# A change to a kernel

A Trainium2 kernel in Tile for eight cores. Each change is traced through the code before it is run; then its result is given, and at the end why.

## The inputs

From the reference program:

~~~python
kernel_name = 'mk_xattn_ffn_d2_seqx_r4_c0152f'
~~~

The reference program's inputs, by name, type and shape, before any split over the cores:

~~~text
x: bfloat16 [32, 128, 1024]
ctx_4096: bfloat16 [32, 128, 1024]
L0_xattn_Wq: bfloat16 [64, 128]
L0_xattn_bq: bfloat16 [64]
L0_xattn_Wk: bfloat16 [64, 128]
L0_xattn_bk: bfloat16 [64]
L0_xattn_Wv: bfloat16 [128, 128]
L0_xattn_bv: bfloat16 [128]
L0_ffn_weight: bfloat16 [1024, 1024]
L0_ffn_bias: bfloat16 [1024]
L0_ffn_gate_w: bfloat16 [8, 1024]
L0_ffn_in_channel_scale: bfloat16 [8, 1024]
L0_ffn_out_channel_scale: bfloat16 [8, 1024]
L1_xattn_Wq: bfloat16 [1024, 1024]
L1_xattn_bq: bfloat16 [1024]
L1_xattn_Wk: bfloat16 [1024, 1024]
L1_xattn_bk: bfloat16 [1024]
L1_ffn_A: bfloat16 [8, 16, 1024]
L1_ffn_B: bfloat16 [8, 1024, 16]
L1_ffn_Wr: bfloat16 [8, 1024]
L1_ffn_br: bfloat16 [8]
~~~

## The kernel

This version passes the check below.

~~~python
import concourse.bass as bass
import concourse.tile as tile
from concourse import mybir
from concourse.masks import make_identity
BF = mybir.dt.bfloat16
F32 = mybir.dt.float32
ALU = mybir.AluOpType
ACT = mybir.ActivationFunctionType
AX = mybir.AxisListType
PSUM = bass.MemoryType.PSUM
CORES = ("core_a", "core_b", "hbm")
NB = 4
GROUPS = [list(range(8))]
SHIFT = 50.0
def input_shard_spec():
    return {
        "x": (CORES, None, None),
        "ctx_4096": (CORES, None, None),
        "L0_ffn_weight": (CORES, None),
        "L0_ffn_gate_w": (None, CORES),
        "L1_xattn_Wk": (None, CORES),
        "L1_ffn_A": (None, None, CORES),
        "L1_ffn_B": (None, CORES, None),
        "L1_ffn_Wr": (None, CORES),
    }
def kernel(tc, ins, outs):
    nc = tc.nc
    out = outs[0]
    V, S, G, T = nc.vector, nc.scalar, nc.gpsimd, nc.tensor
    with (
        tc.sbuf_pool(name="const", bufs=1) as cp,
        tc.sbuf_pool(name="work", bufs=2) as wp,
        tc.tile_pool(name="psb", bufs=2, space=PSUM) as pb,
        tc.tile_pool(name="psa", bufs=2, space=PSUM) as pa,
        tc.tile_pool(name="pst", bufs=2, space=PSUM) as pt,
    ):
        def big():
            return pb.tile([128, 1024], F32, name="big", tag="big")
        def acc(n):
            return pa.tile([128, n], F32, name="acc", tag="acc")
        def trp(shape):
            return pt.tile(shape, BF, name="trp", tag="trp")
        ident = cp.tile([128, 128], BF, name="ident")
        make_identity(nc, ident[:])
        mhalf = cp.tile([128, 1], F32, name="mhalf")
        G.memset(mhalf[:], -0.5)
        wqk0 = cp.tile([64, 260], BF, name="wqk0")
        x_sb, c_sb = [], []
        for b in range(NB):
            x_sb.append(cp.tile([128, 1024], BF, name=f"x{b}"))
            c_sb.append(cp.tile([128, 1024], BF, name=f"c{b}"))
        nc.sync.dma_start(out=c_sb[0][:], in_=ins["ctx_4096"][0, :, :])
        nc.scalar.dma_start(out=wqk0[:, 130:258], in_=ins["L0_xattn_Wk"][:, :])
        nc.sync.dma_start(out=wqk0[:, 0:128], in_=ins["L0_xattn_Wq"][:, :])
        nc.scalar.dma_start(out=x_sb[0][:], in_=ins["x"][0, :, :])
        nc.sync.dma_start(out=wqk0[:, 128:129], in_=ins["L0_xattn_bq"][:].rearrange("(p o) -> p o", o=1))
        wv = cp.tile([128, 128], BF, name="wv")
        nc.sync.dma_start(out=wv[:], in_=ins["L0_xattn_Wv"][:, :])
        wsh = wp.tile([128, 1024], BF, name="osb", tag="osb")
        nc.sync.dma_start(out=wsh[:], in_=ins["L0_ffn_weight"][:, :])
        wk1 = cp.tile([128, 8, 128], BF, name="wk1")
        nc.sync.dma_start(out=wk1[:], in_=ins["L1_xattn_Wk"][:, :].rearrange("(d p) y -> p d y", p=128))
        nc.sync.dma_start(out=c_sb[1][:], in_=ins["ctx_4096"][1, :, :])
        nc.sync.dma_start(out=x_sb[1][:], in_=ins["x"][1, :, :])
        wq1 = wp.tile([128, 8, 1024], BF, name="P", tag="P", bufs=3)
        for h in range(2):
            nc.sync.dma_start(
                out=wq1[:, h * 4:(h + 1) * 4, :],
                in_=ins["L1_xattn_Wq"][h * 512:(h + 1) * 512, :].rearrange("(d p) x -> p d x", p=128),
            )
        for b in range(2, NB):
            nc.sync.dma_start(out=c_sb[b][:], in_=ins["ctx_4096"][b, :, :])
            nc.sync.dma_start(out=x_sb[b][:], in_=ins["x"][b, :, :])
        ash = cp.tile([128, 128], BF, name="ash")
        nc.gpsimd.dma_start(out=ash[:], in_=ins["L1_ffn_A"][:, :, :].rearrange("h r d -> (h r) d"))
        bsh = cp.tile([128, 8, 16], BF, name="bsh")
        nc.gpsimd.dma_start(out=bsh[:], in_=ins["L1_ffn_B"][:, :, :].rearrange("h o r -> o h r"))
        gws = cp.tile([128, 128], BF, name="gws")
        V.memset(gws[:], 0.0)
        nc.gpsimd.dma_start(out=gws[0:8, :], in_=ins["L1_ffn_Wr"][:, :])
        nc.gpsimd.dma_start(out=gws[8:16, :], in_=ins["L0_ffn_gate_w"][:, :])
        bq8 = cp.tile([128, 128], BF, name="bq8")
        V.memset(bq8[:], 0.0)
        nc.gpsimd.dma_start(out=bq8[0:8, :], in_=ins["L1_xattn_bq"][:].rearrange("(a p) -> a p", p=128))
        bv = cp.tile([128, 1], BF, name="bv")
        nc.gpsimd.dma_start(out=bv[:], in_=ins["L0_xattn_bv"][:].rearrange("(p o) -> p o", o=1))
        ics = cp.tile([128, 1024], BF, name="ics")
        ocs = cp.tile([128, 1024], BF, name="ocs")
        V.memset(ics[:], 0.0)
        V.memset(ocs[:], 0.0)
        nc.gpsimd.dma_start(out=ics[0:8, :], in_=ins["L0_ffn_in_channel_scale"][:, :])
        nc.gpsimd.dma_start(out=ocs[0:8, :], in_=ins["L0_ffn_out_channel_scale"][:, :])
        fbias = cp.tile([128, 1024], BF, name="fbias")
        nc.gpsimd.dma_start(
            out=fbias[:],
            in_=ins["L0_ffn_bias"][:].rearrange("(o n) -> o n", o=1).broadcast_to([128, 1024]))
        br = cp.tile([128, 8], BF, name="br")
        nc.gpsimd.dma_start(
            out=br[:], in_=ins["L1_ffn_br"][:].rearrange("(o n) -> o n", o=1).broadcast_to([128, 8]))
        ps = acc(129)
        T.matmul(ps[:, 0:128], wqk0[:, 0:128], wqk0[:, 130:258], start=True, stop=True)
        T.matmul(ps[:, 128:129], wqk0[:, 130:258], wqk0[:, 128:129], start=True, stop=True)
        a0 = cp.tile([128, 128], BF, name="a0")
        V.tensor_copy(a0[:], ps[:, 0:128])
        w0 = cp.tile([128, 1], F32, name="w0")
        V.tensor_copy(w0[:], ps[:, 128:129])
        nshift = cp.tile([128, 1], F32, name="nshift")
        V.memset(nshift[:], -SHIFT)
        tp = trp([128, 128])
        T.transpose(tp[:], wv[:], ident[:])
        wvt = cp.tile([128, 128], BF, name="wvt")
        V.tensor_copy(wvt[:], tp[:])
        def rstd(var, scale):
            ve = wp.tile([128, 2], F32, name="ve", tag="ve", bufs=4)
            G.tensor_scalar(ve[:, 0:1], var, scale, 1e-5, op0=ALU.mult, op1=ALU.add)
            G.tensor_tensor(ve[:, 1:2], ve[:, 0:1], mhalf[:], ALU.pow)
            return ve[:, 1:2]
        def ln_apply(src, mean, rs):
            o = wp.tile([128, 1024], BF, name="lnx", tag="lnx", bufs=3)
            V.tensor_scalar(o[:], src[:], mean, rs, op0=ALU.subtract, op1=ALU.mult)
            return o
        def ln_full(src):
            st = wp.tile([128, 2, 6], F32, name="st", tag="st", bufs=4)
            V.bn_stats(st[:, 0, :], src[:, 0:512])
            V.bn_stats(st[:, 1, :], src[:, 512:1024])
            mv = wp.tile([128, 2], F32, name="mv", tag="mv", bufs=4)
            V.bn_aggr(mv[:], st[:])
            return ln_apply(src, mv[:, 0:1], rstd(mv[:, 1:2], 1.0))
        def ln_sum(src, ssum):
            m = wp.tile([128, 3], F32, name="mm", tag="mm", bufs=4)
            V.tensor_scalar(m[:, 0:1], ssum, 1.0 / 1024.0, None, op0=ALU.mult)
            V.tensor_scalar(m[:, 1:2], ssum, -1.0 / 1024.0, None, op0=ALU.mult)
            sq = wp.tile([128, 1024], BF, name="sq", tag="sq", bufs=1)
            S.activation(sq[:], src[:], ACT.Square, bias=m[:, 1:2], accum_out=m[:, 2:3])
            return ln_apply(src, m[:, 0:1], rstd(m[:, 2:3], 1.0 / 1024.0))
        W1 = 1296
        W2 = 1026
        pay1 = cp.tile([128, W1], BF, name="pay1")
        all1 = cp.tile([128, 8, W1], BF, name="all1")
        pay2 = cp.tile([128, W2], BF, name="pay2")
        all2 = cp.tile([128, 8, W2], BF, name="all2")
        bqc = cp.tile([128, 8], BF, name="bqc")
        def shard_w():
            tp = trp([128, 8, 128])
            for h in range(8):
                T.transpose(tp[:, h, :], wsh[:, h * 128:(h + 1) * 128], ident[:])
            S.activation(pay1[:, 0:1024], tp[:].rearrange("p a b -> p (a b)"), ACT.Sign)
            tp = trp([128, 4, 128])
            T.transpose(tp[:, 0, :], ash[:], ident[:])
            T.transpose(tp[:, 1, :], gws[:], ident[:])
            T.transpose(tp[:, 2, :], bsh[:].rearrange("o h r -> o (h r)"), ident[:])
            T.transpose(tp[:, 3, :], bq8[:], ident[:])
            V.tensor_copy(pay1[:, 1024:1168], tp[:, 0:2, :].rearrange("p a b -> p (a b)")[:, 0:144])
            V.tensor_copy(pay1[:, 1168:1296], tp[:, 2, :])
            V.tensor_copy(bqc[:], tp[:, 3, 0:8])
        def m_half(h):
            mp = acc(512)
            for d in range(8):
                T.matmul(mp[:], wk1[:, d, :], wq1[:, d, h * 512:(h + 1) * 512], start=(d == 0), stop=(d == 7))
            V.tensor_copy(pay2[:, h * 512:(h + 1) * 512], mp[:])
        def m_rest():
            up = acc(1)
            for d in range(8):
                T.matmul(up[:], wk1[:, d, :], bqc[:, d:d + 1], start=(d == 0), stop=(d == 7))
            V.memset(pay2[:, 1024:1026], 0.0)
            V.tensor_copy(pay2[:, 1024:1025], up[:])
            with tc.collective(replica_groups=GROUPS, shared_outs=[all1[:], all2[:]], sems=2) as cc:
                n1 = cc.remote_dma_broadcast_einops(all1[:], pay1[:], remote_sem=cc.sems[0], repeat="R p f -> S p R f")
                n2 = cc.remote_dma_broadcast_einops(all2[:], pay2[:], remote_sem=cc.sems[1], repeat="R p f -> S p R f")
                cc.wait_inc(cc.sems[0], n1, acquire=[all1[:]])
                cc.wait_inc(cc.sems[1], n2, acquire=[all2[:]])
        ct = cp.tile([128, 8, 512], BF, name="ct")
        vsb = []
        for i in range(2):
            v_ = cp.tile([128, 8, 129], BF, name=f"v{i}")
            G.memset(v_[:, :, 128:129], 1.0)
            vsb.append(v_)
        hs, Ps, x1s, ons, ops, xls = {}, {}, {}, {}, {}, {}
        def a_h(b):
            c = c_sb[b]
            gp = big()
            for h in range(2):
                T.matmul(gp[:, h * 512:(h + 1) * 512], a0[:], c[:, h * 512:(h + 1) * 512], start=True, stop=True)
            hs[b] = wp.tile([128, 1024], BF, name="h", tag="h")
            V.tensor_scalar(hs[b][:], gp[:], w0[:], None, op0=ALU.add)
            Ps[b] = wp.tile([128, 8, 1024], BF, name="P", tag="P", bufs=3)
        def a_ln(b):
            xls[b] = ln_full(x_sb[b])
        def a_v(b):
            vp = big()
            for s in range(8):
                T.matmul(vp[:, s * 128:(s + 1) * 128], xls[b][:, s * 128:(s + 1) * 128], wvt[:], start=True, stop=True)
            V.tensor_copy(vsb[b % 2][:, :, 0:128], vp[:].rearrange("p (a b) -> p a b", b=128))
        def a_r(b, s):
            rp = big()
            for h in range(2):
                T.matmul(rp[:, h * 512:(h + 1) * 512], c_sb[b][:, s * 128:(s + 1) * 128],
                         hs[b][:, h * 512:(h + 1) * 512], start=True, stop=True)
            S.activation(Ps[b][:, s, :], rp[:], ACT.Exp, bias=nshift[:])
        def a_pv(b, j):
            if j == 0:
                ons[b] = wp.tile([128, 8, 128], BF, name="on", tag="on")
            if j % 3 == 0:
                ops[b] = pa.tile([128, 3, 129], F32, name="acc", tag="acc")
            op = ops[b]
            for s in range(8):
                T.matmul(op[:, j % 3, :], Ps[b][:, s, j * 128:(j + 1) * 128], vsb[b % 2][:, s, :],
                         start=(s == 0), stop=(s == 7))
            if j % 3 == 2 or j == 7:
                n = j % 3 + 1
                j0 = j - n + 1
                rd = wp.tile([128, 3, 1], F32, name="rd", tag="rd", bufs=4)
                V.reciprocal(rd[:, 0:n, :], op[:, 0:n, 128:129])
                V.tensor_tensor(ons[b][:, j0:j0 + n, :], op[:, 0:n, 0:128],
                                rd[:, 0:n, :].broadcast_to([128, n, 128]), ALU.mult)
        def a_fin(b):
            tp = trp([128, 1024])
            for j in range(8):
                T.transpose(tp[:, j * 128:(j + 1) * 128], ons[b][:, j, :], ident[:])
            x1 = wp.tile([128, 1024], BF, name="x1", tag="x1", bufs=4)
            ss = wp.tile([128, 1], F32, name="ss1", tag="ss1", bufs=4)
            V.scalar_tensor_tensor(x1[:], tp[:], bv[:], x_sb[b][:], op0=ALU.add, op1=ALU.add, accum_out=ss[:])
            x1s[b] = (x1, ss)
        def a_ct(b):
            tp = trp([128, 8, 128])
            for j in range(8):
                T.transpose(tp[:, j, :], c_sb[b][:, j * 128:(j + 1) * 128], ident[:])
            V.tensor_copy(ct[:, :, b * 128:(b + 1) * 128], tp[:])
        ht = cp.tile([128, 8, 512], BF, name="ht")
        def a_H(xb):
            hp = acc(512)
            for y in range(8):
                T.matmul(hp[:], all2[:, y, xb * 128:(xb + 1) * 128], ct[:, y, :], start=(y == 0), stop=(y == 7))
            S.copy(ht[:, xb, :], hp[:])
        a_h(0)
        a_ln(0)
        for s in range(3):
            a_r(0, s)
        shard_w()
        a_r(0, 3)
        a_v(0)
        a_r(0, 4)
        a_h(1)
        a_ln(1)
        for s in range(5, 8):
            a_r(0, s)
        m_half(0)
        m_half(1)
        m_rest()
        for b in range(1, NB):
            for s in range(8):
                a_r(b, s)
                a_pv(b - 1, s)
                if s == 1:
                    a_v(b)
                if s == 3 and b + 1 < NB:
                    a_h(b + 1)
                    a_ln(b + 1)
                if s == 5:
                    a_ct(b - 1)
            a_fin(b - 1)
        a_ct(3)
        a_H(0)
        for j in range(8):
            a_pv(3, j)
            if j % 2 == 1 and j < 7:
                a_H(j // 2 + 1)
        a_fin(3)
        for xb in range(4, 8):
            a_H(xb)
        cup = pa.tile([128, 512], F32, name="acc", tag="acc")
        upad = wp.tile([128, 8, 128], BF, name="xs", tag="xs")
        G.memset(upad[:], 0.0)
        V.tensor_copy(upad[:, :, 0:1], all2[:, :, 1024:1025])
        for y in range(8):
            T.matmul(cup[:], upad[:, y, :], ct[:, y, :], start=(y == 0), stop=(y == 7))
        cu = cp.tile([128, 512], BF, name="cu")
        V.tensor_copy(cu[:], cup[:])
        one0 = cp.tile([128, 128], BF, name="one0")
        G.memset(one0[:], 0.0)
        G.memset(one0[0:1, :], 1.0)
        rpads = []
        for i in range(2):
            r_ = cp.tile([128, 128], BF, name=f"rpad{i}")
            G.memset(r_[:], 0.0)
            rpads.append(r_)
        def transpose_tok(src, tag):
            tp = trp([128, 8, 128])
            for j in range(8):
                T.transpose(tp[:, j, :], src[:, j * 128:(j + 1) * 128], ident[:])
            o = wp.tile([128, 8, 128], BF, name="xT", tag="xT", bufs=4)
            S.copy(o[:], tp[:])
            return o
        def softmax8(lg, width, scale, tag):
            nm = wp.tile([128, 1], F32, name="nm", tag="nm" + tag, bufs=3)
            V.tensor_reduce(nm[:], lg, axis=AX.X, op=ALU.max, negate=True)
            if scale != 1.0:
                nm2 = wp.tile([128, 1], F32, name="nm2", tag="nm2" + tag, bufs=3)
                V.tensor_scalar(nm2[:], nm[:], scale, None, op0=ALU.mult)
                nm = nm2
            e = wp.tile([128, width], BF if width > 8 else F32, name="e", tag="e" + tag, bufs=3)
            dn = wp.tile([128, 2], F32, name="dn", tag="dn" + tag, bufs=3)
            S.activation(e[:], lg, ACT.Exp, bias=nm[:], scale=scale, accum_out=dn[:, 0:1])
            V.reciprocal(dn[:, 1:2], dn[:, 0:1])
            return e, dn
        def chain(b):
            x1, ss1 = x1s[b]
            x1b = wp.tile([128, 1024], BF, name="x1b", tag="x1b")
            G.tensor_tensor(x1b[:], x1[:], fbias[:], ALU.add)
            xl = ln_sum(x1, ss1[:])
            yield
            xT = transpose_tok(xl, "f")
            yield
            lp = acc(8)
            for h in range(8):
                T.matmul(lp[:], xT[:, h, :], all1[:, h, 1160:1168], start=(h == 0), stop=(h == 7))
            e, dn = softmax8(lp[:], 8, 1.0, "g")
            rpad = rpads[b % 2]
            V.tensor_scalar(rpad[:, 0:8], e[:], dn[:, 1:2], None, op0=ALU.mult)
            yield
            tp = trp([128, 128])
            T.transpose(tp[:], rpad[:], ident[:])
            rT = wp.tile([128, 128], BF, name="rT", tag="rT")
            V.tensor_copy(rT[:], tp[:])
            yield
            ip = big()
            for h in range(8):
                T.matmul(ip[:, h * 128:(h + 1) * 128], ics[:, h * 128:(h + 1) * 128], rT[:], start=True, stop=True)
            xs = wp.tile([128, 8, 128], BF, name="xs", tag="xs")
            V.tensor_tensor(xs[:], xT[:], ip[:].rearrange("p (a b) -> p a b", b=128), ALU.mult)
            yield
            op = big()
            for h in range(2):
                T.matmul(op[:, h * 512:(h + 1) * 512], rT[:], ocs[:, h * 512:(h + 1) * 512], start=True, stop=True)
            osb = wp.tile([128, 1024], BF, name="osb", tag="osb")
            S.copy(osb[:], op[:])
            yield
            fp = big()
            for h in range(8):
                for r in range(2):
                    T.matmul(fp[:, r * 512:(r + 1) * 512], xs[:, h, :],
                             all1[:, r * 4:(r + 1) * 4, h * 128:(h + 1) * 128], start=(h == 0), stop=(h == 7))
            pr = wp.tile([128, 1024], BF, name="pr", tag="pr")
            V.tensor_tensor(pr[:], fp[:], osb[:], ALU.mult)
            x2 = wp.tile([128, 1024], BF, name="x2", tag="x2", bufs=3)
            ss2 = wp.tile([128, 1], F32, name="ss2", tag="ss2", bufs=4)
            V.scalar_tensor_tensor(x2[:], pr[:], 1.0, x1b[:], op0=ALU.mult, op1=ALU.add, accum_out=ss2[:])
            xl = ln_sum(x2, ss2[:])
            yield
            xT = transpose_tok(xl, "x")
            yield
            sp = acc(128)
            for k in range(8):
                T.matmul(sp[:], xT[:, k, :], ht[:, k, b * 128:(b + 1) * 128], start=(k == 0), stop=False)
            T.matmul(sp[:], one0[:], cu[:, b * 128:(b + 1) * 128], start=False, stop=True)
            e, dn = softmax8(sp[:], 128, 1.0 / 32.0, "x")
            yield
            tp = trp([128, 128])
            T.transpose(tp[:], e[:], ident[:])
            aT = wp.tile([128, 128], BF, name="aT", tag="aT")
            V.tensor_copy(aT[:], tp[:])
            yield
            ap_ = big()
            for h in range(2):
                T.matmul(ap_[:, h * 512:(h + 1) * 512], aT[:], c_sb[b][:, h * 512:(h + 1) * 512],
                         start=True, stop=True)
            x3 = wp.tile([128, 1024], BF, name="x3", tag="x3", bufs=3)
            ss3 = wp.tile([128, 1], F32, name="ss3", tag="ss3", bufs=4)
            V.scalar_tensor_tensor(x3[:], ap_[:], dn[:, 1:2], x2[:], op0=ALU.mult, op1=ALU.add, accum_out=ss3[:])
            xl = ln_sum(x3, ss3[:])
            yield
            xT = transpose_tok(xl, "l")
            yield
            lp = acc(136)
            for d in range(8):
                T.matmul(lp[:], xT[:, d, :], all1[:, d, 1024:1160], start=(d == 0), stop=(d == 7))
            lg = wp.tile([128, 8], F32, name="lg", tag="lg")
            V.tensor_tensor(lg[:], lp[:, 128:136], br[:], ALU.add)
            e, dn = softmax8(lg[:], 8, 1.0, "l")
            sc = wp.tile([128, 8, 1], F32, name="sc", tag="sc")
            V.tensor_scalar(sc[:, :, 0], e[:], dn[:, 1:2], 16.0, op0=ALU.mult, op1=ALU.mult)
            lo = wp.tile([128, 8, 16], BF, name="lo", tag="lo")
            V.tensor_tensor(lo[:], lp[:, 0:128].rearrange("p (e r) -> p e r", r=16),
                            sc[:].broadcast_to([128, 8, 16]), ALU.mult)
            yield
            tp = trp([128, 128])
            T.transpose(tp[:], lo[:].rearrange("p e r -> p (e r)"), ident[:])
            lT = wp.tile([128, 128], BF, name="lT", tag="lT")
            V.tensor_copy(lT[:], tp[:])
            yield
            fp = big()
            for h in range(2):
                T.matmul(fp[:, h * 512:(h + 1) * 512], lT[:], all1[:, h * 4:(h + 1) * 4, 1168:1296],
                         start=True, stop=True)
            o = wp.tile([128, 1024], BF, name="o", tag="o", bufs=2)
            V.tensor_tensor(o[:], fp[:], x3[:], ALU.add)
            send(b, o)
            yield
        def send(b, o):
            ev = wp.tile([128, 8, 1024], BF, name="P", tag="P", bufs=3)
            with tc.collective(replica_groups=GROUPS, shared_outs=[ev[:]], sems=1) as cc:
                n = cc.remote_dma_broadcast_einops(ev[:], o[:], remote_sem=cc.sems[0], repeat="R p f -> S p R f")
                cc.wait_inc(cc.sems[0], n, acquire=[ev[:]])
            nc.sync.dma_start(
                out=out[:, :, :].rearrange("(r b) p f -> p b r f", b=NB)[:, b, :, :], in_=ev[:])
        SKEW = 4
        gens = [chain(b) for b in range(NB)]
        live = [True] * NB
        step = 0
        while any(live):
            for b in range(NB):
                if live[b] and step >= b * SKEW:
                    try:
                        next(gens[b])
                    except StopIteration:
                        live[b] = False
            step += 1
~~~

## The check

Each version is built for the chip and then run in the instruction-level simulator with its race detector on. The run must end, and the outputs must be finite and agree with the reference within bounds. A version can fail by a data race, a semaphore race, a deadlock, NaN or inf, wrong values, a read of memory that it has not written, or a refusal by the build. The simulator fills memory that was never written with NaN and refuses most reads of bytes that still belong to an earlier tile. Tile gives a tile its slot at its first write; tiles of one tag take their slots in the order in which the code first writes them, while other ready work may be reordered; a deadlock over slots is found when the kernel is built.

## Change 1, to the kernel above

~~~diff
--- before.py
+++ after.py
@@ -232,53 +232,18 @@
             for y in range(8):
                 T.matmul(hp[:], all2[:, y, xb * 128:(xb + 1) * 128], ct[:, y, :], start=(y == 0), stop=(y == 7))
             S.copy(ht[:, xb, :], hp[:])
-        a_h(0)
-        a_ln(0)
-        for s in range(3):
-            a_r(0, s)
-        shard_w()
-        a_r(0, 3)
-        a_v(0)
-        a_r(0, 4)
-        a_h(1)
-        a_ln(1)
-        for s in range(5, 8):
-            a_r(0, s)
-        m_half(0)
-        m_half(1)
-        m_rest()
-        for b in range(1, NB):
-            for s in range(8):
-                a_r(b, s)
-                a_pv(b - 1, s)
-                if s == 1:
-                    a_v(b)
-                if s == 3 and b + 1 < NB:
-                    a_h(b + 1)
-                    a_ln(b + 1)
-                if s == 5:
-                    a_ct(b - 1)
-            a_fin(b - 1)
-        a_ct(3)
-        a_H(0)
-        for j in range(8):
-            a_pv(3, j)
-            if j % 2 == 1 and j < 7:
-                a_H(j // 2 + 1)
-        a_fin(3)
-        for xb in range(4, 8):
-            a_H(xb)
-        cup = pa.tile([128, 512], F32, name="acc", tag="acc")
-        upad = wp.tile([128, 8, 128], BF, name="xs", tag="xs")
-        G.memset(upad[:], 0.0)
-        V.tensor_copy(upad[:, :, 0:1], all2[:, :, 1024:1025])
-        for y in range(8):
-            T.matmul(cup[:], upad[:, y, :], ct[:, y, :], start=(y == 0), stop=(y == 7))
         cu = cp.tile([128, 512], BF, name="cu")
-        V.tensor_copy(cu[:], cup[:])
         one0 = cp.tile([128, 128], BF, name="one0")
         G.memset(one0[:], 0.0)
         G.memset(one0[0:1, :], 1.0)
+        def a_cu():
+            cup = pa.tile([128, 512], F32, name="acc", tag="acc")
+            upad = wp.tile([128, 8, 128], BF, name="xs", tag="xs")
+            G.memset(upad[:], 0.0)
+            V.tensor_copy(upad[:, :, 0:1], all2[:, :, 1024:1025])
+            for y in range(8):
+                T.matmul(cup[:], upad[:, y, :], ct[:, y, :], start=(y == 0), stop=(y == 7))
+            V.tensor_copy(cu[:], cup[:])
         rpads = []
         for i in range(2):
             r_ = cp.tile([128, 128], BF, name=f"rpad{i}")
@@ -403,15 +368,57 @@
                 cc.wait_inc(cc.sems[0], n, acquire=[ev[:]])
             nc.sync.dma_start(
                 out=out[:, :, :].rearrange("(r b) p f -> p b r f", b=NB)[:, b, :, :], in_=ev[:])
-        SKEW = 4
-        gens = [chain(b) for b in range(NB)]
-        live = [True] * NB
-        step = 0
-        while any(live):
+        gens = {}
+        def adv(b, n=1):
+            for _ in range(n):
+                if b not in gens:
+                    gens[b] = chain(b)
+                try:
+                    next(gens[b])
+                except StopIteration:
+                    return
+        a_h(0)
+        a_ln(0)
+        for s in range(3):
+            a_r(0, s)
+        shard_w()
+        a_r(0, 3)
+        a_v(0)
+        a_r(0, 4)
+        a_h(1)
+        a_ln(1)
+        for s in range(5, 8):
+            a_r(0, s)
+        m_half(0)
+        m_half(1)
+        m_rest()
+        for b in range(1, NB):
+            for s in range(8):
+                a_r(b, s)
+                a_pv(b - 1, s)
+                if s == 1:
+                    a_v(b)
+                if s == 3 and b + 1 < NB:
+                    a_h(b + 1)
+                    a_ln(b + 1)
+                if s == 5:
+                    a_ct(b - 1)
+                if b > 1:
+                    adv(b - 2)
+            a_fin(b - 1)
+        a_ct(3)
+        for j in range(8):
+            a_pv(3, j)
+            adv(2)
+            if j % 2 == 1:
+                a_H(j // 2)
+        a_fin(3)
+        a_cu()
+        for xb in range(4, 8):
+            adv(3)
+            a_H(xb)
+        for k in range(4):
+            adv(3)
+        for k in range(20):
             for b in range(NB):
-                if live[b] and step >= b * SKEW:
-                    try:
-                        next(gens[b])
-                    except StopIteration:
-                        live[b] = False
-            step += 1
+                adv(b)
~~~

### Trace

1. The diff by hunk.
 - Hunk 1 removes the driver block (`a_h(0)` through the `cup` matmuls). `cu` and `one0` stay where they were, and `cup`/`upad` move into a new `a_cu()` (tags `acc`, `xs`).
 - Hunk 2 replaces the `SKEW = 4` loop by `adv(b, n=1)`. The driver returns after `send`, with `adv(b - 2)` inside the `b` loop, `adv(2)` inside the last `j` loop, `adv(3)` around `a_H(4..7)`, four more `adv(3)`, then 20 rounds over all four chains. No shape or semaphore changes. The order of first writes changes for the tags `big`, `acc`, `trp`, `lnx`, `xT`, `xs` and others.

2. Segments of `chain`, counted at the yields:
 - 1: `x1b` and ln; 2: `xT` f; 3: `lp`, `rpad`; 4: `rT`; 5: `xs`; 6: `osb`
 - 7: `x2` and ln; 8: `xT` x; 9: `sp`, softmax; 10: `aT`; 11: `x3` and ln
 - 12: `xT` l; 13: `lo`; 14: `lT`; 15: `send`

 At `b=1` no `adv` runs. At `b=2` it runs `adv(0)` for s=0..7, so chain 0 reaches segment 8. At `b=3` chain 1 does the same. In `adv(2)` the 2 is the chain number and `n` stays 1, so eight values of j bring chain 2 to segment 8. Four plus four `adv(3)` bring chain 3 to segment 8. The 20 rounds then step all chains together from segment 9.

3. Are names and bytes ready for the moved reads? `adv(0)` first needs `x1s[0]`, set by `a_fin(0)` at the end of `b=1`; `x1s[1]`, `x1s[2]` and `x1s[3]` likewise precede their chains. Segment 3 reads `all1`, which the collective in `m_rest()` acquires earlier. Segment 9 reads `ht` and `cu`. `a_H(0..3)` run at j=1,3,5,7 and `a_H(4..7)` in the `xb` loop, with `a_cu()` before it, so all are written before the first round. `a_ct(3)` precedes every `a_H`. No read comes before its write.

4. Does `acc` (2 slots) jam in the last `j` loop? Its order begins op for j=0..2, `hp` for `a_H(0)` at j=1, then `lp` of chain 2 at j=2. The `S.copy` into `ht` frees `hp`, and op is freed by the multiply at j=2, which precedes that `lp`. The later triples at j=3..5 and j=6..7 finish alongside short-lived `hp` tiles. Every release comes from code already passed, so this closes.

5. Does `xT` (4 slots) jam? First writes run f0, x0, f1, x1, f2, x2, f3, x3. An f tile is last read in segment 5 and an x tile in segment 9. At x3 the live tiles are x0, x1 and x2; f3 was released at chain 3's segment 5. Slots come from a free pool, so one is free.

6. `lnx` has 3 slots. In `b=2`, `xls[2]` lives until `a_v(2)` at s=1, while chain 0's first `xl` is written at s=0 and read at s=1; `xls[3]` comes at s=3 and chain 0's second `xl` at s=6, read at s=7. At most two are live. `x1b` (2 slots) is written in segment 1 and last read in segment 7, and the chains do these segments one after another. `xs` takes xs0, xs1, xs2, upad, xs3; each is spent by matmuls before the second next one.

7. `x2` has `tag="x2", bufs=3`. It is written in segment 7 by `V.scalar_tensor_tensor(x2[:], pr[:], ...)` and last read in segment 11 by `V.scalar_tensor_tensor(x3[:], ap_[:], dn[:, 1:2], x2[:], ...)`. With the old skew, chain 3 reached segment 7 at step 18 and chain 0 reached segment 11 at step 10, so three slots sufficed. In the new order chains 0, 1 and 2 each stop at segment 8 holding an `x2`. Chain 3's segment 7 is the third of the four trailing `adv(3)` calls. All three slots are then held, and no chain has begun segment 9. The write of chain 3's `x2` must wait for a segment 11.

8. Can reordering of ready work lift chain 0 to segment 11 first? Its segment 9 needs `ht`, `cu`, an `acc` slot and the softmax tags. All earlier `acc` tiles, including chain 3's `lp` in segment 3, can be finished, so segment 9 can run ahead. Segment 10 then does `tp = trp([128, 128])` and `T.transpose(tp[:], e[:], ident[:])`. That is a `trp` tile, and tiles of one tag get their first writes in code order. Chain 3's segment 8, the fourth trailing `adv(3)`, writes a `trp` tile in `transpose_tok(xl, "x")` earlier in the code. Its input `xl` is `ln_sum(x2, ss2[:])` of chain 3, which needs chain 3's `x2`.

9. The waits in order:
 - `x2` of chain 3 waits for a slot held by `x2` of chain 0, 1 or 2.
 - Each of those is released only after its chain's segment 11.
 - Segment 11 needs `ap_` from `aT`, and `aT` is copied from the segment 10 `trp` tile.
 - That `trp` tile must follow the `trp` tile of chain 3's segment 8.
 - That one needs `x2` of chain 3.

 This is a closed cycle. Chains 1 and 2 offer no way out, since their segment 10 tiles come later still. The second `trp` buffer does not help, because the order of first writes is what blocks.

10. Correction check on "held": could an `x2` be released after its ln? `x2` is the in1 operand of the segment 11 instruction, and a tile's release depends on all its accessors. It cannot.

11. `dnx`, 3 slots: chain 3's segment 9 `dn` waits for a segment 11 `x3`. Chain 0's segments 10 and 11 come before chain 3's in every tag involved and do not use chain 3's `dn`, so this alone would resolve. `ex` resolves sooner, at segment 10.

12. `x3` has 3 slots, with writes in segment 11 and the last read in segment 15 (`V.tensor_tensor(o[:], fp[:], x3[:], ALU.add)`). In lockstep, chain 3's `x3` waits for a segment 15. Chain 0's segment 14 needs a `trp` tile, and in code order that follows chain 3's segment 12 `trp`, which needs chain 3's `x3`. This is a second cycle of the same shape, met later.

13. Weighing: values, operands and addresses are those of the old code, and no race or unwritten read appeared. The `x2` cycle does not depend on timing. It follows from three slots, four live tiles and the order within `trp`, and slot allocation meets it while the kernel is built, before the `x3` cycle. The forecast is a deadlock over slots.

Verdict before the run: it deadlocks (chance of passing: 4 in 100).

### Result

The version deadlocked.

~~~text
concourse.bass_interp.DeadlockException: Deadlock detected!
Tile x2_1361 (needed by I-1363, InstTensorScalarPtr from kernel.py::312) is waiting for a slot of tag 'x2' (without tag= or offset=, a tile's tag is its name) of pool 'work' (bufs=3); all of that tag's slots are held by x2_1173, x2_695, x2_938.
If the tiles on a line above must be live at the same time, raise bufs= for their tag or give some of them another tag.
Core 0, ins I-1365, InstTensorScalarPtr from kernel.py::131 deadlocked waiting for instruction I-1363, InstTensorScalarPtr from kernel.py::312 to complete in instruction I-1365
Core 0, ins I-1366, InstTensorScalarPtr from kernel.py::132 deadlocked waiting for instruction I-1363, InstTensorScalarPtr from kernel.py::312 to complete in instruction I-1366
Core 0, ins I-1368, InstActivation from kernel.py::134 deadlocked waiting for instruction I-1363, InstTensorScalarPtr from kernel.py::312 to complete in instruction I-1368
Core 0, ins I-1368, InstActivation from kernel.py::134 deadlocked waiting for instruction I-1366, InstTensorScalarPtr from kernel.py::132 to complete in instruction I-1368
Core 0, ins I-1370, InstTensorScalarPtr from kernel.py::115 deadlocked waiting for instruction I-1368, InstActivation from kernel.py::134 to complete in instruction I-1370
Core 0, ins I-1371, InstTensorTensor from kernel.py::116 deadlocked waiting for instruction I-1370, InstTensorScalarPtr from kernel.py::115 to complete in instruction I-1371
Core 0, ins I-1373, InstTensorScalarPtr from kernel.py::120 deadlocked waiting for instruction I-1363, InstTensorScalarPtr from kernel.py::312 to complete in instruction I-1373
Core 0, ins I-1373, InstTensorScalarPtr from kernel.py::120 deadlocked waiting for instruction I-1365, InstTensorScalarPtr from kernel.py::131 to complete in instruction I-1373
Core 0, ins I-1373, InstTensorScalarPtr from kernel.py::120 deadlocked waiting for instruction I-1371, InstTensorTensor from kernel.py::116 to complete in instruction I-1373
[cut]
~~~

## Trying a fix

Steps 7 to 9 found it: `x2_1361`, needed by I-1363, is chain 3's tile; holders `x2_695`, `x2_938`, `x2_1173` are likely chains 0 to 2. Four slots are needed, here shared with the expired `x1` tiles. Step 12's `x3` needs a fourth as well.

~~~diff
--- before.py
+++ after.py
@@ -308,5 +308,5 @@
             pr = wp.tile([128, 1024], BF, name="pr", tag="pr")
             V.tensor_tensor(pr[:], fp[:], osb[:], ALU.mult)
-            x2 = wp.tile([128, 1024], BF, name="x2", tag="x2", bufs=3)
+            x2 = wp.tile([128, 1024], BF, name="x2", tag="x1", bufs=4)
             ss2 = wp.tile([128, 1], F32, name="ss2", tag="ss2", bufs=4)
             V.scalar_tensor_tensor(x2[:], pr[:], 1.0, x1b[:], op0=ALU.mult, op1=ALU.add, accum_out=ss2[:])
@@ -330,5 +330,5 @@
                 T.matmul(ap_[:, h * 512:(h + 1) * 512], aT[:], c_sb[b][:, h * 512:(h + 1) * 512],
                          start=True, stop=True)
-            x3 = wp.tile([128, 1024], BF, name="x3", tag="x3", bufs=3)
+            x3 = wp.tile([128, 1024], BF, name="x3", tag="x3", bufs=4)
             ss3 = wp.tile([128, 1], F32, name="ss3", tag="ss3", bufs=4)
             V.scalar_tensor_tensor(x3[:], ap_[:], dn[:, 1:2], x2[:], op0=ALU.mult, op1=ALU.add, accum_out=ss3[:])
~~~

When `x1` of chain 3 is written, the other three slots hold `x2` of chains 0 to 2; it dies in segment 1, before chain 3's `x2`. Four `x3` tiles fit too. SBUF was near 206 KiB of about 208; dropping tag `x2` frees 6 KiB and `x3` takes 2. The remaining waits on `dnx`, `lnx`, `xT`, `lo` and `lT` look acyclic; a miscount there is the main risk. Chance of passing: 88 in 100.

The patched version passed the check.

The pass confirms that four slots shared by `x1` and `x2`, with four for `x3`, let the build finish and keep the outputs in bounds; the patched version was not run on a chip. The patch cures the fault and keeps the whole new driver. It gives up separate slots for `x1` and `x2`, so a write of one may wait for a reader of the other. The `x3` hunk was not tested alone. Naming chains 0 to 2 as the holders was an inference, but a firm one: `chain` makes one `x2` tile for each of the four chains, and the message names four in all, one waiting and three holding.

## Why change 1 failed

The deciding rule is that a tile waits while all slots of its tag are held, and that no slot comes free when the instruction that would release it lies, by the first-write order of another tag, behind a tile whose data come from the waiting one. The first half is in the message; the first-write order comes from the stated check. In the starting kernel `SKEW = 4` protected these lines: chain 0 reaches segment 11 at step 10, chain 3 segment 7 at step 18.

On a chip. The build stops while the instructions are being ordered, so no program exists and nothing reaches a chip.

The trace in hindsight. Steps 7 to 9 decided it, and they hold. The result settles the doubt in step 8, whether reordering could free a slot first: the build stopped at exactly that `x2`. The `trp` link rests on the stated first-write order, as the printed part of the message does not show it. Step 12's second cycle over `x3` was never reached, since `x2` stopped the build, and the patched version gives that tag a fourth slot, so its pass does not test the cycle either. Step 11's finding that `dnx` with three slots resolves fits the patched version, which leaves that tag alone.

To carry over. When a driver changes how far several generators advance before any one finishes, recount for each tag the tiles written but not yet last read against `bufs`. Where the count exceeds `bufs`, check whether the releasing reads lie behind the waiting write, by their data or by the first-write order of another tag.
